# A change to a kernel

A Trainium2 kernel in raw Bass. Each change is traced through the code before it is run; then its result is given, and at the end why.

## The inputs

From the reference program:

~~~python
kernel_name = 'mk_adaln_attn_ffn_d1_seqx_r4_f3e687'
~~~

The reference program's inputs, by name, type and shape:

~~~text
x: float32 [4, 512, 512]
fside_BxSxS_0: float32 [4, 512, 512]
cond_512: float32 [4, 128]
L0_cond_w: float32 [512]
L0_cond_u: float32 [512]
L0_attn_Wq: float32 [512, 2048]
L0_attn_Wk: float32 [512, 2048]
L0_attn_Wv: float32 [512, 2048]
L0_attn_Wo: float32 [2048, 512]
L0_attn_betas: float32 [1, 16, 1, 128]
L0_cond2_w: float32 [512]
L0_cond2_u: float32 [512]
L0_ffn_W1: float32 [2048, 512]
L0_ffn_W2: float32 [512, 2048]
L0_ffn_W3: float32 [2048, 512]
~~~

## The kernel

This version passes the check below. Parts that the changes do not touch are left out, as marked.

~~~python
from contextlib import ExitStack
import concourse.bass as bass
from concourse import mybir
F32 = mybir.dt.float32
F32R = mybir.dt.float32r
ALU = mybir.AluOpType
ACT = mybir.ActivationFunctionType
AX_X = mybir.AxisListType.X
P = 128
NB = 4
T = 512
C = 512
NC = C // P
H = 16
SEG = 128
NSEG = T // SEG
NG = 8
NRING = 6
NSTAGE = 3
BG = 750
HID = 2048
SCALE = float(P) ** -0.5
RSQ = float(HID) ** -0.5
NEG = -3.0e38
PE, DV, AC, PL, SP = "tensor", "vector", "scalar", "gpsimd", "sync"
class Queues:
    def __init__(self, nc, ctx):
        self.nc, self.ctx = nc, ctx
        self.todo = {e: [] for e in (PE, DV, AC, PL, SP)}
        self.sems, self.count, self.seen = {}, {}, {}
        self.last = {}
    def step(self, name, by):
        if name not in self.sems:
            self.sems[name] = self.ctx.enter_context(self.nc.semaphore(name))
            self.count[name] = 0
        self.count[name] += by
        return name, self.count[name]
    def put(self, eng, waits, fn, name=None, by=1):
        need = []
        for n, v in waits:
            if self.seen.get((eng, n), 0) < v:
                self.seen[(eng, n)] = v
                need = [x for x in need if x[0] != n] + [(n, v)]
        mark = self.step(name, by) if name else None
        if mark:
            self.last[(eng, name)] = mark
        self.todo[eng].append((need, fn, name, by))
        return mark
    def dma(self, waits, out, in_, name):
        return self.put(SP, waits, lambda e: e.dma_start(out, in_), name, 16)
    def run(self, block):
        def program(todo):
            def body(e):
                for need, fn, name, by in todo:
                    for n, v in need:
                        e.wait_ge(self.sems[n], v)
                    if fn is None:
                        continue
                    ins = fn(e)
                    if name:
                        ins.then_inc(self.sems[name], by)
            return body
        block.tensor(program(self.todo[PE]))
        block.vector(program(self.todo[DV]))
        block.scalar(program(self.todo[AC]))
        block.gpsimd(program(self.todo[PL]))
        block.sync(program(self.todo[SP]))
def adaln_attn_ffn(nc, xT_d, fT_d, cond_d, wu_d, wq_d, wk_d, wv_d, wo_d, betas_d,
                   w1_d, w3_d, w2_d, ident_d, mask_d, had_d, out_d):
    beta_s = nc.dram_tensor("beta_s", [2, H, P], F32).ap()
    ratio_s = nc.dram_tensor("ratio_s", [NB, NC, P, T], F32).ap()
    x1_s = nc.dram_tensor("x1_s", [NB, P, NC, T], F32).ap()
    w2_s = nc.dram_tensor("w2_s", [8, P, 16, 64], F32).ap()
    with ExitStack() as ctx:
        Q = Queues(nc, ctx)
        def sb(stack, name, shape, dt=F32):
            return stack.enter_context(nc.sbuf_tensor(name, shape, dt))
        banks = {n: ctx.enter_context(nc.psum_tensor("ps" + n, [P, 512], F32))
# ... lines 79 to 82 left out
        wl = [sb(ctx, f"wl{i}", [P, 1024], F32R) for i in range(NRING)]
        stage = [sb(ctx, f"stage{i}", [P, 512]) for i in range(NSTAGE)]
        wu = sb(ctx, "wu", [P, 4, NC])
        ucut = sb(ctx, "ucut", [P, 2, NC])
# ... lines 87 to 91 left out
        EK, EKV, EU, EUV, NF, DF, ER, OY = (
            sb(two, n, [P, T]) for n in ("EK", "EKV", "EU", "EUV", "NF", "DF", "ER", "OY"))
        NBK = sb(two, "NBK", [P, T + 1])
        DBK = sb(two, "DBK", [P, T + 1])
        two.close()
        three = ExitStack()
        HA, HB, HO = (sb(three, n, [P, 1024]) for n in ("HA", "HB", "HO"))
        HH = sb(three, "HH", [P, 1024], F32R)
        HL = sb(three, "HL", [P, 1024], F32R)
# ... lines 101 to 107 left out
        sb(ctx, "pad", [P, 32])
        one = ExitStack()
        xb = sb(one, "xb", [P, NC, T])
        ah = sb(one, "ah", [P, 16, 256], F32R)
        al = sb(one, "al", [P, 16, 256], F32R)
        qT = sb(one, "qT", [P, 2, T])
        kT = sb(one, "kT", [P, 2, T])
        sq = sb(one, "sq", [P, 2, T])
        sk = sb(one, "sk", [P, 2, T])
        v = [sb(one, f"v{i}", [P, NSEG, 2, P + 1]) for i in range(2)]
        vs = sb(one, "vs", [P, NSEG, 2, P])
        S = sb(one, "S", [P, 2, T])
        pT = sb(one, "pT", [P, 2, T])
        kn = sb(one, "kn", [P, 2, 3, P])
        t2 = sb(one, "t2", [P, 2, 3, P])
        mem = sb(one, "mem", [P, 2, P + 1])
        mem0 = sb(one, "mem0", [P, P + 1])
        delta = sb(one, "delta", [P, 2, P + 1])
        bet = sb(one, "bet", [P, 256])
        omb = sb(one, "omb", [P, 256])
        etmp = sb(one, "etmp", [P, T])
        ident = sb(one, "ident", [P, P])
        mask = sb(one, "mask", [P, P])
        st = sb(one, "st", [P, 4, 2, NSEG])
        rz = sb(one, "rz", [P, 2, 2])
        one.close()
        x = sb(ctx, "x", [P, NB, NC, T])
        zh = yh + [sb(ctx, f"zh{i}", [P, NC, T], F32R) for i in (2, 3)]
        zl = yl + [sb(ctx, f"zl{i}", [P, NC, T], F32R) for i in (2, 3)]
        hh += [sb(ctx, "hh1", [P, 2, T], F32R)]
        hl += [sb(ctx, "hl1", [P, 2, T], F32R)]
        cb = S[:, 0, :]
        bt = S[0:H, 1, 0:P]
        m_wu = Q.dma([], wu[:, :, :], wu_d, "d_wu")
        m_cb = Q.dma([], cb, cond_d.to_broadcast([P, NB * P]), "d_cb")
        m_kx = {}
# ... lines 144 to 152 left out
        c1 = Q.put(DV, [m_cb], lambda e: e.tensor_reduce(
            tf[:, 0, :], cb.rearrange("p (b t) -> p b t", b=NB), AX_X, ALU.add), "v_c")
        e_t = Q.put(AC, [c1], lambda e: e.activation(tf[:, 1, :], tf[:, 0, :], ACT.Exp, scale=-1.0), "a_c")
        c1 = Q.put(DV, [e_t], lambda e: e.tensor_scalar_add(tf[:, 1, :], tf[:, 1, :], 1.0), "v_c")
        c1 = Q.put(DV, [c1], lambda e: e.reciprocal(tf[:, 0, :], tf[:, 1, :]), "v_c")
        c1 = Q.put(DV, [c1], lambda e: e.tensor_scalar(tf[:, 1, :], tf[:, 0, :], 0.5, 0.5, ALU.mult, ALU.add), "v_c")
        m_s = Q.put(DV, [c1], lambda e: e.tensor_scalar(tf[:, 2, :], tf[:, 0, :], 0.2, 0.8, ALU.mult, ALU.add), "v_c")
        for b in range(NB):
            m_dec = Q.put(DV, [c1, m_s, e_w], lambda e, b=b: e.tensor_scalar(
                dec[:, b, :, :], dec0[:, :, :], tf[:, 1, b:b + 1], None, ALU.mult), "v_c")
        m_cut = Q.put(DV, [m_wu], lambda e: e.tensor_scalar(
            ucut[:, :, :], wu[:, 1:4:2, :], -1.0, 30.0, ALU.mult, ALU.add), "v_c")
        m_nb0 = Q.put(DV, [], lambda e: e.memset(NBK[:, T:T + 1], 0.0), "v_c")
        m_nb0 = Q.put(DV, [], lambda e: e.memset(DBK[:, T:T + 1], 0.0), "v_c")
        def early_constants():
# ... lines 168 to 170 left out
            c = Q.put(DV, [c], lambda e: e.tensor_scalar(
                S[0:H, 1, 2 * P:3 * P], S[0:H, 1, P:2 * P], -1.0, 1.0, ALU.mult, ALU.add), "v_c")
            a = Q.dma([c], beta_s[0], S[0:H, 1, P:2 * P], "d_b0")
            b = Q.dma([c], beta_s[1], S[0:H, 1, 2 * P:3 * P], "d_b1")
# ... lines 175 to 179 left out
            return a, b, d
        order = [(g, b) for b in range(NB) for g in range(NG)]
        stream, windex = [], {}
        def streamed(k, g, key):
            windex[k, key] = len(stream)
            stream.append((k, g))
        for n in range(-1, len(order)):
            if n >= 0 and n % 4 == 0 and n > 0:
                for i in range(8):
                    streamed("o", i, (n - 1, i))
            if n + 1 < len(order):
                for k in "vkq":
                    streamed(k, order[n + 1][0], n + 1)
# ... lines 193 to 201 left out
        W = {"next": 0, "load": 0, "split": 0, "half": [], "ready": {}, "slot": {},
# ... lines 203 to 205 left out
        def load_halves():
            while W["load"] < 2 * len(stream) and W["load"] < W["split"] + NSTAGE:
# ... lines 208 to 219 left out
                W["load"] += 1
        def split_weights(limit=1):
            n = 0
            while W["next"] < len(stream) and n < limit:
                i = W["next"]
                k = stream[i][0]
                if not W["free"]:
                    return
                load_halves()
                if W["load"] < 2 * i + 2 and k == "2" and not m_w2s:
                    return
                slot, free = W["free"].pop(0)
                W["slot"][i] = slot
                marks = []
                for half in range(2):
                    s = (2 * i + half) % NSTAGE
                    m_in = W["half"][2 * i + half]
                    if k == "2":
                        hi = wh[slot][:, :].rearrange("p (a n d) -> p n a d", a=2, n=8)[:, 4 * half:4 * half + 4]
                        lo = wl[slot][:, :].rearrange("p (a n d) -> p n a d", a=2, n=8)[:, 4 * half:4 * half + 4]
                        raw = stage[s][:, :].rearrange("p (n a d) -> p n a d", n=4, a=2)
                    else:
                        hi = wh[slot][:, 512 * half:512 * half + 512]
                        lo = wl[slot][:, 512 * half:512 * half + 512]
                        raw = stage[s][:, :]
                    if k == "o":
                        a = Q.put(AC, [m_in] + free, lambda e, hi=hi, raw=raw: e.activation(hi, raw, ACT.Copy), "a_wh")
                    else:
                        a = Q.put(PL, [m_in] + free, lambda e, hi=hi, raw=raw: e.tensor_scalar(
                            hi, raw, 1.0, 0.0, ALU.mult, ALU.add), "p_wh")
                    p = Q.put(PL, [a, m_in] + free, lambda e, lo=lo, raw=raw, hi=hi: e.tensor_tensor(
                        lo, raw, hi, ALU.subtract), "p_wl")
                    stage_free[s] = [a, p]
                    marks += [a, p]
                    W["split"] += 1
                    load_halves()
                    if half == 0 and W["load"] < 2 * i + 2:
                        raise AssertionError("a weight's second half is not there")
                W["next"] = i + 1
                W["ready"][i] = marks
                n += 1
        bank_free = {n: [] for n in banks}
        def passes(bank, out, terms, waits, name, part=(0, 1), free=True):
            k, n = part
            if free and k == 0:
                waits = waits + bank_free[bank]
            pairs = [p for (lh, ll), (rh, rl) in terms for p in ((lh, rh), (lh, rl), (ll, rh))]
            first, end = k * len(pairs) // n, (k + 1) * len(pairs) // n
            for i in range(first, end):
                a, c = pairs[i]
                m = Q.put(PE, waits if i == first else [], lambda e, a=a, c=c, i=i: e.matmul(
                    out, a, c, start=(i == 0), stop=(i == len(pairs) - 1)), name if i == len(pairs) - 1 else None)
            return m
        y_ready = {}
        y_free = {0: [], 1: []}
        tiles = [(i, b, c) for i, b in ((0, 0), (0, 1), (1, 0), (0, 2), (1, 1), (0, 3), (1, 2), (1, 3)) for c in range(NC)]
        B = {"EK": [], "EU": [], "N": [], "kfree": {0: [], 1: []}, "ER": [], "OY": []}
        m_ratio = {}
        A = {n: {} for n in range(len(tiles) + 1)}
        firsts = [n for n, t in enumerate(tiles) if t[0] == 0]
        def k_load(n):
            if 2 <= n < len(tiles):
                _, b, c = tiles[n]
                m_kx[n] = Q.dma(B["kfree"][n % 2], kx[n % 2][:, :], fT_d[b, :, c, :], f"d_k{n % 2}")
        def er_load(n):
            if n in firsts and n > 0:
                _, b, c = tiles[n]
                m_er[n] = Q.dma(B["ER"], ER[:, :], xT_d[b, :, c, :], "d_er")
        def a_min(n):
            if n < len(tiles):
                k = kx[n % 2][:, :]
                A[n]["mn"] = Q.put(DV, [m_kx[n]] + B["EK"], lambda e: e.tensor_scalar(EK[:, :], k, 30.0, None, ALU.min), "v_sc")
        def a_exp(n):
            if n < len(tiles):
                A[n]["ek"] = Q.put(AC, [A[n]["mn"]], lambda e: e.activation(EK[:, :], EK[:, :], ACT.Exp), "a_ek")
        def a_mul(n):
            if n < len(tiles):
                k = kx[n % 2][:, :]
                A[n]["ekv"] = Q.put(PL, [A[n]["ek"]] + B["EK"], lambda e: e.tensor_tensor(EKV[:, :], EK[:, :], k, ALU.mult), "p_ekv")
        def b_min(n):
            if n < len(tiles):
                k, (i, b, c) = kx[n % 2][:, :], tiles[n]
                A[n]["mu"] = Q.put(DV, [m_kx[n], m_cut] + B["EU"], lambda e: e.tensor_scalar(
                    EU[:, :], k, ucut[:, i, c:c + 1], None, ALU.min), "v_sc")
        def b_exp(n):
            if n < len(tiles):
                i, b, c = tiles[n]
                A[n]["eu"] = Q.put(AC, [A[n]["mu"]], lambda e: e.activation(
                    EU[:, :], EU[:, :], ACT.Exp, bias=wu[:, 2 * i + 1, c:c + 1]), "a_eu")
        def b_mul(n):
            if n < len(tiles):
                k = kx[n % 2][:, :]
                A[n]["euv"] = Q.put(PL, [A[n]["eu"]] + B["EU"], lambda e: e.tensor_tensor(EUV[:, :], EU[:, :], k, ALU.mult), "p_euv")
                B["kfree"][n % 2] = [A[n]["euv"], A[n]["ekv"]]
        def e_exp(n):
            if n in firsts:
                A[n]["er"] = Q.put(AC, [m_er[n]], lambda e: e.activation(ER[:, :], ER[:, :], ACT.Exp, scale=-1.0), "a_er")
        def scan_steps(n):
# ... lines 318 to 320 left out
            M = {}
            after = ([f for f in firsts if f > n] or [None])[0]
            def s1():
                k_load(n + 2)
                M["nf"] = Q.put(DV, [A[n]["ekv"], m_dec] + B["N"], lambda e: e.tensor_tensor_scan(
                    NF[:, :], db, EKV[:, :], 0.0, ALU.mult, ALU.add), "v_sc")
            def s2():
                M["nb"] = Q.put(DV, [A[n]["ekv"]], lambda e: e.tensor_tensor_scan(
                    NBK[:, T - 1::-1], db, EKV[:, ::-1], 0.0, ALU.mult, ALU.add), "v_sc")
            def s3():
                M["df"] = Q.put(DV, [A[n]["ek"]], lambda e: e.tensor_tensor_scan(
                    DF[:, :], db, EK[:, :], 0.0, ALU.mult, ALU.add), "v_sc")
            def s4():
                M["db"] = Q.put(DV, [A[n]["ek"]], lambda e: e.tensor_tensor_scan(
                    DBK[:, T - 1::-1], db, EK[:, ::-1], 0.0, ALU.mult, ALU.add), "v_sc")
                B["EK"] = [M["db"]]
            def n1():
                M["n"] = Q.put(DV, [M["nb"], m_nb0], lambda e: e.scalar_tensor_tensor(
                    NF[:, :], NBK[:, 1:T + 1], d, NF[:, :], ALU.mult, ALU.add), "v_sc")
            def n2():
                M["n"] = Q.put(DV, [M["n"], A[n]["euv"]], lambda e: e.tensor_tensor(
                    NF[:, :], NF[:, :], EUV[:, :], ALU.add), "v_sc")
            def d1():
                M["d"] = Q.put(DV, [M["db"]], lambda e: e.scalar_tensor_tensor(
                    DF[:, :], DBK[:, 1:T + 1], d, DF[:, :], ALU.mult, ALU.add), "v_sc")
            def d2():
                M["d"] = Q.put(DV, [M["d"], A[n]["eu"]], lambda e: e.tensor_tensor(
                    DF[:, :], DF[:, :], EU[:, :], ALU.add), "v_sc")
                B["EU"] = [M["d"]]
            def d3():
                M["d"] = Q.put(DV, [M["d"]], lambda e: e.tensor_scalar(
                    DF[:, :], DF[:, :], 1e-8, None, ALU.max), "v_sc")
            def d4():
                if i == 0:
                    M["d"] = Q.put(DV, [M["d"], A[n]["er"]], lambda e: e.scalar_tensor_tensor(
                        DF[:, :], ER[:, :], 1.0, DF[:, :], ALU.add, ALU.mult), "v_sc")
                    B["ER"] = [M["d"]]
            def rc(j):
                M["r"] = Q.put(DV, [M["d"]], lambda e: e.reciprocal(
                    DBK[:, 128 * j:128 * j + 128], DF[:, 128 * j:128 * j + 128]), "v_sc")
                if j == 0 and i == 0 and after is not None:
                    er_load(after)
            def out():
                M["o"] = Q.put(DV, [M["r"]] + B["OY"], lambda e: e.scalar_tensor_tensor(
                    OY[:, :], NF[:, :], tf[:, 2, b:b + 1], DBK[:, 0:T], ALU.mult, ALU.mult), "v_sc")
                B["N"] = [M["o"]]
            def store():
                m = M["o"]
                if i == 0:
                    s = b % 2
                    free = y_free.get(b, [])
                    h = Q.put(AC, [m] + free, lambda e: e.activation(yh[s][:, c, :], OY[:, :], ACT.Copy), "a_yh")
                    l = Q.put(PL, [h, m] + free, lambda e: e.tensor_tensor(
                        yl[s][:, c, :], OY[:, :], yh[s][:, c, :], ALU.subtract), "p_yl")
                    y_ready.setdefault(b, []).extend([h, l])
                    B["OY"] = [l, h]
                else:
# ... lines 378 to 380 left out
            N = n + 1
# ... lines 382 to 386 left out
        def had_steps():
            M = {}
            def first():
                bar = [Q.last[DV, "v_sc"], Q.last[PL, "p_ekv"], Q.last[PL, "p_euv"], Q.last[AC, "a_eu"],
                       Q.last[AC, "a_ek"], Q.last[AC, "a_yh"], Q.last[AC, "a_er"], Q.last[SP, "d_rs"],
                       Q.last[PL, "p_yl"]]
                M["ha"] = bar
                M["out"] = bar
                M["hb"] = bar
                d = Q.dma(bar, hadf[:, :], had_d, "d_had")
                M["had"] = Q.put(AC, [d], lambda e: e.activation(had[:, :], hadf[:, :], ACT.Copy), "a_had")
                M["load"] = Q.dma(bar, HA[:, :], w2_d[0].rearrange("p a d -> p (a d)"), "d_h")
            def level(lv):
                w = 64 << lv
                a = [HA, HB][lv % 2][:, :].rearrange("p (x t w) -> p x t w", t=2, w=w)
                o = [HB, HA][lv % 2][:, :].rearrange("p (x t w) -> p x t w", t=2, w=w)
                waits = [M["load"]] if lv == 0 else [M["lv"]]
                if lv == 0:
                    waits = waits + M["hb"]
                Q.put(DV, waits, lambda e: e.tensor_tensor(
                    o[:, :, 0, :], a[:, :, 0, :], a[:, :, 1, :], ALU.add), "v_h")
                M["lv"] = Q.put(DV, [], lambda e: e.tensor_tensor(
                    o[:, :, 1, :], a[:, :, 0, :], a[:, :, 1, :], ALU.subtract), "v_h")
            def parts(n):
                M["hi"] = Q.put(AC, [M["lv"]] + M.get("pe", M["ha"]), lambda e: e.activation(HH[:, :], HA[:, :], ACT.Copy), "a_h")
                M["lo"] = Q.put(PL, [M["hi"]], lambda e: e.tensor_tensor(HL[:, :], HA[:, :], HH[:, :], ALU.subtract), "p_h")
                M["hb"] = [M["lo"]]
            def load(n):
                M["load"] = Q.dma([M["lo"], M["hi"]], HA[:, :], w2_d[n + 1].rearrange("p a d -> p (a d)"), "d_h")
            def mult(n, j):
                bank = next_g()
                bk = banks[bank]
                cut = slice(512 * j, 512 * j + 512)
                Q.put(PE, bank_free[bank] + [M["had"], M["hi"], M["lo"]], lambda e: e.matmul(
                    bk[:, :], had[:, :], HH[:, cut], start=True, stop=False))
                m = Q.put(PE, [], lambda e: e.matmul(
                    bk[:, :], had[:, :], HL[:, cut], start=False, stop=True), "pe_h")
                M["pe"] = [m]
                o = Q.put(AC, [m] + M["out"], lambda e: e.activation(
                    HO[:, cut], bk[:, :], ACT.Copy, scale=RSQ), "a_ho")
                bank_free[bank] = [o]
                M["ho"] = o
            def save(n):
                M["out"] = [Q.dma([M["ho"]], w2_s[n].rearrange("p a d -> p (a d)"), HO[:, :], "d_ho")]
                if n == 7:
                    m_w2s[:] = M["out"]
            steps = [(1000, first)]
            for n in range(8):
                steps += [(1250, lambda lv=lv: level(lv)) for lv in range(4)]
                steps += [(1000, lambda n=n: parts(n)), (1000, wait)]
                if n < 7:
                    steps += [(0, lambda n=n: load(n))]
                steps += [(0, None), (1000, lambda n=n: mult(n, 0)), (0, None), (1000, lambda n=n: mult(n, 1)),
                          (1000, wait), (0, lambda n=n: save(n))]
            return steps
        def wait():
            return
        gi = [0]
        def next_g():
            gi[0] += 1
            return f"G{gi[0] % 2}"
        background = []
        for n in range(len(tiles)):
            background += [(cost, fn, n) for cost, fn in scan_steps(n)]
        background += [(cost, fn, len(tiles)) for cost, fn in had_steps()]
        at = [0]
        whole = [False]
        def work(ns):
            while ns > 0 and at[0] < len(background):
                cost, fn, tile = background[at[0]]
                if tile < len(tiles) and tiles[tile][0] == 0 and tiles[tile][1] not in y_free:
                    return
                if tile > len(tiles) and tile - len(tiles) + 3 not in y_free:
                    return
                if fn is None and not whole[0]:
                    return
                at[0] += 1
                if fn is not None:
                    fn()
                ns -= cost
        def work_until(tile):
            while at[0] < len(background) and background[at[0]][2] <= tile:
                fn = background[at[0]][1]
                at[0] += 1
                if fn is not None:
                    fn()
        D = {}
        def kq(n, which, j, part):
            g, b = order[n]
            wi = windex[which, n]
            slot, ys = W["slot"][wi], b % 2
            if part == 0:
                D["bank"] = next_g()
            bank = D["bank"]
            terms = [((wh[slot][:, 256 * c + 128 * j:256 * c + 128 * j + 128],
                       wl[slot][:, 256 * c + 128 * j:256 * c + 128 * j + 128]),
                      (yh[ys][:, c, :], yl[ys][:, c, :])) for c in range(NC)]
            m = passes(bank, banks[bank][:, :], terms, W["ready"][wi] + y_ready[b], "pe_g", part=(part, 2))
            if part == 0:
                return
            if j == 1:
                W["free"].append((slot, [m]))
                if g == NG - 1 and which == "q":
                    y_free[b + 2] = [m]
            dst, sig = (qT, sq) if which == "q" else (kT, sk)
            a = Q.put(AC, [m] + D.get("scores", []), lambda e: e.activation(dst[:, j, :], banks[bank][:, :], ACT.Copy), "a_qk")
            bank_free[bank] = [a]
            D[which, j] = a
            p = Q.put(AC, [m] + D.get("etmp", []), lambda e: e.activation(
                etmp[:, :], banks[bank][:, :], ACT.Relu, scale=-1.0), "a_mn")
            bank_free[bank] = [p]
            x2 = Q.put(AC, [p], lambda e: e.activation(etmp[:, :], etmp[:, :], ACT.Exp, scale=-1.0), "a_e")
            old = D.get("am3" if which == "q" else "dk2", [])
            s = Q.put(DV, [x2, a] + old, lambda e: e.scalar_tensor_tensor(
                sig[:, j, :], dst[:, j, :], 1.0, etmp[:, :], ALU.add, ALU.max), "v_sg")
            D["etmp"] = [s]
            D["s" + which, j] = s
        def vv(n, half, part):
            g, b = order[n]
            wi = windex["v", n]
            slot, ys = W["slot"][wi], b % 2
            if part == 0:
                D["bank"] = next_g()
            bank = D["bank"]
            bk = banks[bank]
            t = 2 * half + part
            terms = [((yh[ys][:, c, 128 * t:128 * t + 128], yl[ys][:, c, 128 * t:128 * t + 128]),
                      (wh[slot][:, 256 * c:256 * c + 256], wl[slot][:, 256 * c:256 * c + 256])) for c in range(NC)]
            m = passes(bank, bk[:, 256 * part:256 * part + 256], terms, W["ready"][wi] + y_ready[b], "pe_g", free=(part == 0))
            if part == 0:
                return
            if half == 1:
                W["free"].append((slot, [m]))
            vt = v[n % 2]
            a = Q.put(AC, [m] + D.get(("u2", n - 2), []), lambda e: e.activation(
                vt[:, 2 * half:2 * half + 2, :, 0:P], bk[:, :].rearrange("p (t h d) -> p t h d", t=2, h=2), ACT.Copy), "a_v")
            bank_free[bank] = [a]
            D["v", n, half] = a
        def v_scaled(n):
            load_omb(n)
            vt = v[n % 2]
            for j in range(2):
                m = Q.put(PL, [D["v", n, 0], D["v", n, 1], D["omb"]] + D.get("pv", []), lambda e, j=j: e.tensor_tensor(
                    vs[:, :, j, :], vt[:, :, j, 0:P],
                    omb[:, 128 * j:128 * j + 128].rearrange("p (a d) -> p a d", a=1).to_broadcast([P, NSEG, P]),
                    ALU.mult), "p_vs")
            D["vs"] = m
        def load_omb(n):
            g = order[n][0]
            if True:
                w = [D["vs"]] if "vs" in D else []
                D["omb"] = Q.dma(w + [m_beta[1]], omb[:, :],
                                 beta_s[1, 2 * g:2 * g + 2, :].rearrange("(o h) d -> o (h d)", o=1).to_broadcast([P, 256]), "d_om")
        def load_bet(n):
            g = order[n][0]
            if True:
                w = D.get("t2_3", [])
                D["bet"] = Q.dma(w + [m_beta[0]], bet[:, :],
                                 beta_s[0, 2 * g:2 * g + 2, :].rearrange("(o h) d -> o (h d)", o=1).to_broadcast([P, 256]), "d_be")
        def wo(n, i):
            wi = windex["o", (n, i)]
            slot = W["slot"][wi]
            if i == 0:
                D["wo_banks"] = [next_g(), next_g()]
            for dc in range(NC):
                bank = D["wo_banks"][dc // 2]
                out = banks[bank][:, 256 * (dc % 2):256 * (dc % 2) + 256]
                pairs = []
                for jj in range(2):
                    lo = 512 * jj + 128 * dc
                    j = 2 * i + jj
                    pairs += [(wh[slot][:, lo:lo + 128], ah[:, j, :]), (wh[slot][:, lo:lo + 128], al[:, j, :]),
                              (wl[slot][:, lo:lo + 128], ah[:, j, :])]
                for k, (a, c) in enumerate(pairs):
                    start = i == 0 and k == 0 and dc % 2 == 0
                    stop = i == 7 and k == 5
                    w = (W["ready"][wi] + D["att"] + bank_free[bank]) if k == 0 else []
                    m = Q.put(PE, w, lambda e, a=a, c=c, out=out, start=start, stop=stop: e.matmul(
                        out, a, c, start=start, stop=stop, skip_group_check=True), "pe_o" if k == 5 else None)
                if i == 7 and dc % 2 == 1:
                    D["wo_done", dc // 2] = m
            W["free"].append((slot, [m]))
            if i < 7:
                return
            D["wo"] = [m]
            b, half = order[n][1], (n % 8) // 4
            for dc in range(NC):
                bank = D["wo_banks"][dc // 2]
                src_ = banks[bank][:, 256 * (dc % 2):256 * (dc % 2) + 256].rearrange("p (h s r) -> p h s r", h=8, s=4)
                dst = xb[:, dc, :].rearrange("p (s h r) -> p h s r", s=4, h=16)[:, 8 * half:8 * half + 8]
                a = Q.put(DV, [D["wo_done", dc // 2], m_xb[b]], lambda e, src_=src_, dst=dst: e.tensor_tensor(
                    dst, dst, src_, ALU.add), "v_x")
                bank_free[bank] = [a]
            if half == 1:
                def keep(dc):
                    m_x1[b] = Q.dma([a], x1_s[b, :, dc, :], xb[:, dc, :], "d_x1")
                def fetch(dc):
                    m_xb[b + 1] = Q.dma([m_x1[b]], xb[:, dc, :], xT_d[b + 1, :, dc, :], "d_xb")
                later.extend(lambda dc=dc: keep(dc) for dc in range(NC))
                if b + 1 < NB:
                    later.extend(lambda dc=dc: fetch(dc) for dc in range(NC))
                else:
                    while later:
                        later.pop(0)()
        m_x1 = {}
        later = []
        def seg(s):
            return slice(SEG * s, SEG * s + SEG)
# ... lines 595 to 623 left out
        def update(n, s):
            for j in range(2):
                bk = banks[f"Z{j}"]
                rhs = v[n % 2][:, 0, j, :] if s == 0 else delta[:, j, :]
                w = [D["kn", j], m_beta[2]] + ([D["v", n, 0]] if s == 0 else [D["delta", j]])
                m = Q.put(PE, w + bank_free[f"Z{j}"], lambda e, j=j, bk=bk, rhs=rhs: e.matmul(
                    bk[:, 258:387], kn[:, j, s, :], rhs, start=True, stop=True), "pe_u")
                prev = mem0[:, :] if s == 0 else mem[:, j, :]
                t = Q.put(DV, [m] + D.get("am", []) + D.get(("mem", j), []), lambda e, j=j, bk=bk, prev=prev: e.tensor_tensor(
                    mem[:, j, :], bk[:, 258:387], prev, ALU.add), "v_mem")
                bank_free[f"Z{j}"] = [t]
                D["mem", j] = [t]
            if s == 2:
                D["u2", n] = [m]
        def recall(n, s):
            for j in range(2):
# ... lines 640 to 650 left out
                if s < 3:
                    t = Q.put(DV, [r, D["v", n, 0], D["v", n, 1]], lambda e, j=j, bk=bk: e.scalar_tensor_tensor(
                        delta[:, j, 0:P], bk[:, 0:128], rz[:, j, 0:1], v[n % 2][:, s, j, 0:P], ALU.mult, ALU.subtract,
                        reverse1=True), "v_r")
                    D["delta", j] = t
                t = Q.put(DV, [r, D["bet"]], lambda e, j=j, bk=bk: e.scalar_tensor_tensor(
                    t2[:, j, s - 1, :], bk[:, 129:257], rz[:, j, 1:2], bet[:, 128 * j:128 * j + 128],
                    ALU.mult, ALU.mult), "v_r")
                bank_free[f"Z{j}"] = [t]
                D["rz", j] = [t]
                D["t2", j, s] = t
            D["am"] = [m]
            if s == 3:
                D["am3"] = [m]
                D["t2_3"] = [t]
            if s == 2:
                D["dk2"] = [m]
        def turn_p(n):
            for j in range(2):
                bk = banks[f"Y{j}"]
                for s in range(NSEG):
                    m = Q.put(PE, (D["exp", j] + [m_id] + bank_free[f"Y{j}"]) if s == 0 else [], lambda e, j=j, s=s, bk=bk: e.transpose(
                        bk[:, seg(s)], S[:, j, seg(s)], ident[:, :]), "pe_pt" if s == 3 else None)
                a = Q.put(AC, [m] + D.get("pv", []), lambda e, j=j, bk=bk: e.activation(
                    pT[:, j, :], bk[:, :], ACT.Copy), "a_pt")
                D["pT", j] = a
                D["p_read", j] = m
                bank_free[f"Y{j}"] = [a]
            D["rd"] = [Q.put(DV, D["exp", 1] + D["exp", 0], lambda e: e.reciprocal(
                st[:, 3, :, :], st[:, 2, :, :]), "v_rd")]
        def pv(n):
            for j in range(2):
                bk = banks[f"X{j}"]
                for s in range(NSEG):
                    m = Q.put(PE, ([D["pT", j], D["vs"]] + bank_free[f"X{j}"]) if s == 0 else [], lambda e, j=j, s=s, bk=bk: e.matmul(
                        bk[:, seg(s)], pT[:, j, seg(s)], vs[:, s, j, :], start=True, stop=True), "pe_pv" if s == 3 else None)
                D["ad", j] = m
            D["pv"] = [m]
        def join(n, s):
            for j in range(2):
# ... lines 691 to 695 left out
                else:
                    t = Q.put(DV, w + [D["t2", j, s]], lambda e, j=j, bk=bk: e.scalar_tensor_tensor(
                        S[:, j, seg(s)], bk[:, seg(s)], st[:, 3, j, s:s + 1], t2[:, j, s - 1, :],
                        ALU.mult, ALU.add), "v_at")
                bank_free[f"X{j}"] = [t]
                D["join", j] = t
        def turn_att(n):
            if n % 4 == 0:
                D["att"] = []
            for j in range(2):
                bk = banks[f"Y{j}"]
                for s in range(NSEG):
                    m = Q.put(PE, ([D["join", j]] + bank_free[f"Y{j}"]) if s == 0 else [], lambda e, j=j, s=s, bk=bk: e.transpose(
                        bk[:, seg(s)], S[:, j, seg(s)], ident[:, :]), "pe_at" if s == 3 else None)
                D["at"] = [m]
                h = 2 * (n % 4) + j
                turned = bk[:, :].rearrange("p (s j) -> p j s", j=16)
                hi, lo = ah[:, :, 32 * h:32 * h + 32], al[:, :, 32 * h:32 * h + 32]
                a = Q.put(AC, [m] + D.get("wo", []), lambda e, hi=hi, turned=turned: e.activation(hi, turned, ACT.Copy), "a_at")
                t = Q.put(DV, [a], lambda e, hi=hi, lo=lo, turned=turned: e.tensor_tensor(lo, turned, hi, ALU.subtract), "v_al")
                bank_free[f"Y{j}"] = [t]
                D["att"] = D["att"] + [a, t]
        z_ready = {}
        F = {}
        rt_free, sg_free = {}, {}
        def modulate(b, bar=None):
            z_ready[b] = []
            M = {}
            def load():
                if not rt_free:
                    w = [Q.last[PL, "p_h"], Q.last[DV, "v_h"], Q.last[AC, "a_ho"], Q.last[PE, "pe_h"],
                         Q.last[AC, "a_h"], Q.last[SP, "d_ho"]]
                    rt_free.update({i: w for i in range(2)})
                    sg_free.update({i: w for i in range(6)})
                for c in range(NC):
                    M["sg", c] = Q.dma(sg_free[c] + [m_x1[b]], sg[c][:, :], x1_s[b, :, c, :], f"d_sg{c}")
                for c in range(2):
                    ratio(c)
            def ratio(c):
                s = c % 2
                M["rt", c] = Q.dma(rt_free[s] + [m_ratio[b, c]], rt[s][:, :], ratio_s[b, c], f"d_rt{s}")
            def sigmoid():
                for c in range(NC):
                    M["a", c] = Q.put(AC, [M["sg", c]], lambda e, c=c: e.activation(
                        sg[c][:, :], sg[c][:, :], ACT.Sigmoid), "a_z")
            def times(c):
                s = c % 2
                M["t", c] = Q.put(DV, [M["a", c], M["rt", c]], lambda e: e.tensor_tensor(
                    sg[c][:, :], sg[c][:, :], rt[s][:, :], ALU.mult), "v_z")
                rt_free[s] = [M["t", c]]
                if c < 2:
                    ratio(c + 2)
            def parts(c):
                w = y_free[4 + b] if bar is None else bar
                h = Q.put(AC, [M["t", c]] + w, lambda e: e.activation(zh[b][:, c, :], sg[c][:, :], ACT.Copy), "a_z")
                l = Q.put(PL, [M["t", c], h] + w, lambda e: e.tensor_tensor(
                    zl[b][:, c, :], sg[c][:, :], zh[b][:, c, :], ALU.subtract), "p_z")
                sg_free[c] = [l, h]
                z_ready[b] += [h, l]
            return ([(1500, load), (1500, wait), (1500, wait), (1500, sigmoid), (1500, wait)]
                    + [(1000, lambda c=c: times(c)) for c in range(NC)],
                    [(800, lambda c=c: parts(c)) for c in range(NC)])
        background += [(cost, fn, len(tiles) + 1) for part in modulate(0) for cost, fn in part]
        background += [(cost, fn, len(tiles) + 2) for part in modulate(1) for cost, fn in part]
        ffn = [(g, b) for g in range(NG) for b in range(NB)]
        bar = []
        names = list(banks)
        bi = [0]
        def next_bank():
            bi[0] += 1
            return names[bi[0] % 8]
        sgi = [0]
        h_used = {0: [], 1: bar}
        U = {}
        def up_part(n, bank_of, j, k):
            g, b = ffn[n]
            last = n + 1 == len(ffn) or ffn[n + 1][0] != g
            wi = windex[k, g]
            slot = W["slot"][wi]
            U["bank", k] = bank_of()
            bk = banks[U["bank", k]]
            terms = [((wh[slot][:, 256 * c + 128 * j:256 * c + 128 * j + 128],
                       wl[slot][:, 256 * c + 128 * j:256 * c + 128 * j + 128]),
                      (zh[b][:, c, :], zl[b][:, c, :])) for c in range(NC)]
            U[k] = passes(U["bank", k], bk[:, :], terms, W["ready"][wi] + z_ready[b], "pe_g")
            if last and j == 1:
                W["free"].append((slot, [U[k]]))
            if k == "1":
                U["s"] = s = 4 + sgi[0] % 2 if n == 0 else sgi[0] % 6
                sgi[0] += 1
                t_ = sg[s]
                a = Q.put(AC, [U["1"]] + sg_free[s], lambda e: e.activation(t_[:, :], bk[:, :], ACT.Sigmoid), "a_f")
                U["t"] = Q.put(DV, [a], lambda e: e.tensor_tensor(t_[:, :], bk[:, :], t_[:, :], ALU.mult), "v_f")
                bank_free[U["bank", "1"]] = [U["t"]]
                return
            s = U["s"]
            t_ = sg[s]
            t = Q.put(DV, [U["t"], U["3"]], lambda e: e.tensor_tensor(t_[:, :], bk[:, :], t_[:, :], ALU.mult), "v_f")
            bank_free[U["bank", "3"]] = [t]
            o = n % 2
            h = Q.put(AC, [t] + h_used[o], lambda e: e.activation(hh[o][:, j, :], t_[:, :], ACT.Copy), "a_f")
            l = Q.put(PL, [h, t] + h_used[o], lambda e: e.tensor_tensor(
                hl[o][:, j, :], t_[:, :], hh[o][:, j, :], ALU.subtract), "p_f")
            sg_free[s] = [l, h]
            F.setdefault(n, []).extend([h, l])
        def up(n):
            for j in range(2):
                for k in "13":
                    up_part(n, next_bank, j, k)
                split_weights(1)
        a_min(0)
        b_min(0)
# ... lines 808 to 813 left out
        load_halves()
        work_until(0)
        split_weights(1)
        work_until(1)
        split_weights(1)
        work_until(2)
        split_weights(1)
        work_until(3)
        load_bet(0)
        for half in range(2):
            for part in range(2):
                vv(0, half, part)
        v_scaled(0)
        for which in "kq":
            for j in range(2):
                for part in range(2):
                    kq(0, which, j, part)
        split_weights(2)
        def now(steps):
            for _, fn in steps:
                fn()
        bg = BG
        ups = {"k00": (0, "1"), "k10": (0, "3"), "q00": (1, "1"), "q10": (1, "3")}
        def fill(n, what):
            if later:
                later.pop(0)()
            if n < len(order):
                if what[0] == "v":
                    vv(n, int(what[1]), int(what[2]))
                    if what == "v11":
                        D["vs_due"] = n
                else:
                    kq(n, what[0], int(what[1]), int(what[2]))
            elif what in ups:
                up_part(0, next_g, *ups[what])
            split_weights(1)
            whole[0] = what[-1] == "1" or n == len(order)
            work(bg)
            whole[0] = False
        for n in range(len(order)):
            nx = n + 1
            if nx < len(order):
                b = order[nx][1]
                if b not in y_ready or len(y_ready[b]) < 2 * NC:
                    work_until([i for i, t in enumerate(tiles) if t == (0, b, NC - 1)][0])
            burst = n % 4 == 0 and n > 0
            pieces = ["v00", "v01", "v10", "v11", "k00", "k01", "k10", "k11", "q00", "q01", "q10", "q11"]
            todo = [0]
            def between(k):
                if burst:
                    if todo[0] < 8:
                        wo(n - 1, todo[0])
                        todo[0] += 1
                        split_weights(1)
                        work(2 * bg)
                else:
                    for _ in range(k):
                        fill(nx, pieces[todo[0]])
                        todo[0] += 1
            if n > 0:
                load_bet(n)
            s1(n)
            between(1)
            update(n, 0)
            between(1)
            recall(n, 1)
            between(2)
            turn_p(n)
            update(n, 1)
            between(1)
            recall(n, 2)
            pv(n)
            join(n, 0)
            if nx < len(order) and not burst:
                v_scaled(nx)
            between(2)
            update(n, 2)
            join(n, 1)
            between(1)
            join(n, 2)
            recall(n, 3)
            join(n, 3)
            between(2)
            if burst:
                while todo[0] < 8:
                    between(1)
            turn_att(n)
            if burst:
                for p in pieces:
                    fill(nx, p)
                    if p == "v11" and nx < len(order):
                        v_scaled(nx)
            else:
                between(2)
            whole[0] = True
            work(bg)
            whole[0] = False
        for i in range(8):
            split_weights(1)
            wo(len(order) - 1, i)
            work(3 * bg)
            if i == 3:
                work_until(len(tiles) + 2)
                z2 = modulate(2, bar)
                now(z2[0])
        bar[:] = list(Q.last.values())
        split_weights(3)
        m_x = {}
        def load_x(b):
            m_x[b] = Q.dma(bar + [m_x1[b]], x[:, b, :, :], x1_s[b], f"d_xx{b}")
        def down(n):
            g, b = ffn[n]
            last = n + 1 == len(ffn) or ffn[n + 1][0] != g
            wi = windex["2", g]
            slot = W["slot"][wi]
            o = n % 2
            for dc in range(NC):
                bank = next_bank()
                terms = [((wh[slot][:, 512 * j + 128 * dc:512 * j + 128 * dc + 128],
                           wl[slot][:, 512 * j + 128 * dc:512 * j + 128 * dc + 128]),
                          (hh[o][:, j, :], hl[o][:, j, :])) for j in range(2)]
                m = passes(bank, banks[bank][:, :], terms, W["ready"][wi] + F[n], "pe_g")
                a = Q.put(DV, [m, m_x[b]], lambda e, bank=bank, dc=dc: e.tensor_tensor(
                    x[:, b, dc, :], x[:, b, dc, :], banks[bank][:, :], ALU.add), "v_x")
                bank_free[bank] = [a]
                if g == NG - 1:
                    outs.append(Q.dma([a], out_d[b, :, dc, :], x[:, b, dc, :], "d_out"))
            h_used[o] = [m]
            if last:
                W["free"].append((slot, [m]))
                split_weights(2)
        outs = []
        for n in range(len(ffn) + 1):
            if 0 < n < len(ffn):
                up(n)
            if n == 0:
                load_x(0)
                now(z2[1])
            if n == 1:
                z3 = modulate(3, bar)
                now(z3[0])
                now(z3[1])
                for b in (1, 2, 3):
                    load_x(b)
            if n > 0:
                down(n - 1)
        Q.put(SP, [outs[-1]], None)
        Q.run(ctx.enter_context(nc.Block()))
_OUT = (NB, P, NC, T)
def kernel(x, fside_BxSxS_0, cond_512, L0_cond_w, L0_cond_u, L0_attn_Wq, L0_attn_Wk, L0_attn_Wv, L0_attn_Wo,
           L0_attn_betas, L0_cond2_w, L0_cond2_u, L0_ffn_W1, L0_ffn_W2, L0_ffn_W3):
    import numpy as np
    import concourse.bacc as bacc
    from concourse.bass_utils import run_bass_kernel_spmd as run
    def fresh(a):
        return np.ascontiguousarray(a)
    def channels(a):
        a = np.asarray(a).reshape(NB, T, NC, P)
        return fresh(a.transpose(0, 3, 2, 1))
    def columns(w):
        a = np.asarray(w).reshape(NC, P, NG, 256)
        return fresh(a.transpose(2, 1, 0, 3)).reshape(NG, P, 2, 512)
    ident = np.eye(P, dtype=np.float32)
    mask = np.where(np.tril(np.ones((P, P), bool)), np.float32(0), np.float32(NEG)).astype(np.float32)
    had = np.ones((1, 1), np.float32)
    while had.shape[0] < P:
        had = np.block([[had, had], [had, -had]]).astype(np.float32)
    wo = fresh(np.asarray(L0_attn_Wo).reshape(NG, 2, P, C).transpose(0, 2, 1, 3))
# ... lines 982 to 992 left out
    args = [nc.dram_tensor("in_" + k, list(a.shape), F32, kind="ExternalInput").ap() for k, a in arrays.items()]
    args.append(nc.dram_tensor("out_0", list(_OUT), F32, kind="ExternalOutput").ap())
# ... lines 995 to 999 left out
~~~

## The check

Each version is built for the chip and then run in the instruction-level simulator with its race detector on. The run must end, and the outputs must be finite and agree with the reference within bounds. A version can fail by a data race, a semaphore race, a deadlock, NaN or inf, wrong values, a read of memory that it has not written, or a refusal by the build. The simulator fills memory that was never written with NaN and refuses most reads of bytes that still belong to an earlier tile.

## Change 1, to the kernel above

~~~diff
--- before.py
+++ after.py
@@ -16,8 +16,12 @@
 NSEG = T // SEG
 NG = 8
 NRING = 6
-NSTAGE = 3
+NSTAGE = 4
 BG = 750
+A = 800
+STEADY = [0, A, A, 0, A, A, 0, A, A, A, A, A]
+BURST = [A] * 8
+AFTER = 1200
 HID = 2048
 SCALE = float(P) ** -0.5
 RSQ = float(HID) ** -0.5
@@ -125,7 +129,7 @@
         delta = sb(one, "delta", [P, 2, P + 1])
         bet = sb(one, "bet", [P, 256])
         omb = sb(one, "omb", [P, 256])
-        etmp = sb(one, "etmp", [P, T])
+        etmps = [sb(one, f"etmp{i}", [P, T]) for i in range(2)]
         ident = sb(one, "ident", [P, P])
         mask = sb(one, "mask", [P, P])
         st = sb(one, "st", [P, 4, 2, NSEG])
@@ -471,6 +475,7 @@
                 if fn is not None:
                     fn()
         D = {}
+        behind = []
         def kq(n, which, j, part):
             g, b = order[n]
             wi = windex[which, n]
@@ -492,15 +497,18 @@
             a = Q.put(AC, [m] + D.get("scores", []), lambda e: e.activation(dst[:, j, :], banks[bank][:, :], ACT.Copy), "a_qk")
             bank_free[bank] = [a]
             D[which, j] = a
-            p = Q.put(AC, [m] + D.get("etmp", []), lambda e: e.activation(
+            etmp = etmps[j]
+            p = Q.put(AC, [m] + D.get(("etmp", j), []), lambda e: e.activation(
                 etmp[:, :], banks[bank][:, :], ACT.Relu, scale=-1.0), "a_mn")
             bank_free[bank] = [p]
             x2 = Q.put(AC, [p], lambda e: e.activation(etmp[:, :], etmp[:, :], ACT.Exp, scale=-1.0), "a_e")
-            old = D.get("am3" if which == "q" else "dk2", [])
-            s = Q.put(DV, [x2, a] + old, lambda e: e.scalar_tensor_tensor(
-                sig[:, j, :], dst[:, j, :], 1.0, etmp[:, :], ALU.add, ALU.max), "v_sg")
-            D["etmp"] = [s]
-            D["s" + which, j] = s
+            def sigma():
+                old = D.get("am3" if which == "q" else "dk2", [])
+                s = Q.put(DV, [x2, a] + old, lambda e: e.scalar_tensor_tensor(
+                    sig[:, j, :], dst[:, j, :], 1.0, etmp[:, :], ALU.add, ALU.max), "v_sg")
+                D["etmp", j] = [s]
+                D["s" + which, j] = s
+            behind.append(sigma)
         def vv(n, half, part):
             g, b = order[n]
             wi = windex["v", n]
@@ -712,9 +720,11 @@
                 turned = bk[:, :].rearrange("p (s j) -> p j s", j=16)
                 hi, lo = ah[:, :, 32 * h:32 * h + 32], al[:, :, 32 * h:32 * h + 32]
                 a = Q.put(AC, [m] + D.get("wo", []), lambda e, hi=hi, turned=turned: e.activation(hi, turned, ACT.Copy), "a_at")
-                t = Q.put(DV, [a], lambda e, hi=hi, lo=lo, turned=turned: e.tensor_tensor(lo, turned, hi, ALU.subtract), "v_al")
-                bank_free[f"Y{j}"] = [t]
-                D["att"] = D["att"] + [a, t]
+                def low(j=j, a=a, hi=hi, lo=lo, turned=turned):
+                    t = Q.put(DV, [a], lambda e: e.tensor_tensor(lo, turned, hi, ALU.subtract), "v_al")
+                    bank_free[f"Y{j}"] = [t]
+                    D["att"] = D["att"] + [a, t]
+                behind.append(low)
         z_ready = {}
         F = {}
         rt_free, sg_free = {}, {}
@@ -830,11 +840,13 @@
                     kq(0, which, j, part)
         split_weights(2)
         def now(steps):
-            for _, fn in steps:
+            for fn in steps:
                 fn()
         bg = BG
         ups = {"k00": (0, "1"), "k10": (0, "3"), "q00": (1, "1"), "q10": (1, "3")}
-        def fill(n, what):
+        def fill(n, what, ns):
+            due = behind[:]
+            behind.clear()
             if later:
                 later.pop(0)()
             if n < len(order):
@@ -848,8 +860,11 @@
                 up_part(0, next_g, *ups[what])
             split_weights(1)
             whole[0] = what[-1] == "1" or n == len(order)
-            work(bg)
+            work(ns)
             whole[0] = False
+            now(due)
+        now(behind)
+        behind.clear()
         for n in range(len(order)):
             nx = n + 1
             if nx < len(order):
@@ -862,13 +877,16 @@
             def between(k):
                 if burst:
                     if todo[0] < 8:
+                        due = behind[:]
+                        behind.clear()
                         wo(n - 1, todo[0])
+                        split_weights(1)
+                        work(BURST[todo[0]])
                         todo[0] += 1
-                        split_weights(1)
-                        work(2 * bg)
+                        now(due)
                 else:
                     for _ in range(k):
-                        fill(nx, pieces[todo[0]])
+                        fill(nx, pieces[todo[0]], STEADY[todo[0]])
                         todo[0] += 1
             if n > 0:
                 load_bet(n)
@@ -898,9 +916,13 @@
                 while todo[0] < 8:
                     between(1)
             turn_att(n)
-            if burst:
+            if n == len(order) - 1:
+                between(2)
+                now(behind)
+                behind.clear()
+            elif burst:
                 for p in pieces:
-                    fill(nx, p)
+                    fill(nx, p, AFTER)
                     if p == "v11" and nx < len(order):
                         v_scaled(nx)
             else:
@@ -915,7 +937,7 @@
             if i == 3:
                 work_until(len(tiles) + 2)
                 z2 = modulate(2, bar)
-                now(z2[0])
+                now(fn for _, fn in z2[0])
         bar[:] = list(Q.last.values())
         split_weights(3)
         m_x = {}
@@ -948,11 +970,11 @@
                 up(n)
             if n == 0:
                 load_x(0)
-                now(z2[1])
+                now(fn for _, fn in z2[1])
             if n == 1:
                 z3 = modulate(3, bar)
-                now(z3[0])
-                now(z3[1])
+                now(fn for _, fn in z3[0])
+                now(fn for _, fn in z3[1])
                 for b in (1, 2, 3):
                     load_x(b)
             if n > 0:
~~~

### Trace

1. Hunks in order.
 - Constants: `NSTAGE` 3→4 (one more `stage` tile, 2 KiB a partition), plus module names `A`, `STEADY`, `BURST`, `AFTER`.
 - `etmp` becomes `etmps[0..1]`, another 2 KiB.
 - `behind = []` is added.
 - `kq`: the scratch is `etmps[j]`, the wait key is `("etmp", j)`, and the DVE step that writes `sq`/`sk` becomes a closure `sigma` appended to `behind`.
 - `turn_att`: the DVE subtract into `al` becomes `low`, also deferred, together with `bank_free["Yj"]` and `D["att"]`.
 - `now` takes plain callables, and its later callers pass generators.
 - `fill` and `between` snapshot `behind`, do their piece, then run the snapshot, with new work budgets.
 - One flush `now(behind)` stands before the main loop, and one at the last n.

2. Names. `A = 800` is module level; the function has its own local `A = {n: {} ...}`, and `STEADY` and `BURST` are evaluated at import. No clash arises. `fill` has two call sites, both with three arguments. `low` binds `j, a, hi, lo, turned` as defaults, and `sigma` closes over the locals of one `kq` call. Late binding does no harm.

3. Stage ring of 4. `s = (2 * i + half) % NSTAGE` follows the constant. For i=0 the halves use 0 and 1; for i=1, 2 and 3; for i=2, 0 and 1 again. The loading side (`load_halves`) is left out, apart from its limit `W["split"] + NSTAGE`, so its buffer choice is not seen.

4. Space. Growth is 4 KiB a partition. Several tiles are declared in left-out lines (87 to 91, 101 to 107), so the total cannot be formed. No finding rests on it.

5. `low` in the steady case. Is a Y bank reused before its release is updated? After `turn_att(n)` come `fill` p10 and p11; p10 takes `due` with both `low`s and runs them at its end. Pieces use `next_g()` banks G0/G1 only. At n=3 the `low`s run in p10 of n=3, before `wo(3, 0)` in the burst of n=4 reads `D["att"]`. At n=31, `between(2)` runs them before the final `wo`. The write to `al` waits on `a`, which waits on `D["wo"]`. This place is in order.

6. `sigma` in a middle trip, n=1 preparing nx=2. Twelve pieces run. k01 (p5) queues sigma(k,0), which runs at the end of p6. k11 (p7) queues sigma(k,1), run at the end of p8. q01 (p9) queues sigma(q,0), run in p10. q11 (p11) queues sigma(q,1), run in the first `between(1)` of n=2, after `s1(2)`.
 When q01 at p9 asks for `D.get(("etmp", 0), [])`, it finds sigma(k,0) from p6. When q11 asks for key 1, it finds sigma(k,1) from p8. So the scratch is released properly in a steady trip.

7. Is qT or kT overwritten before a deferred sigma reads it? `a` for (k,0) of the next trip has no wait on DVE. ScalarE's queue is strict FIFO by the Trainium skill's PSUM page, and an earlier ScalarE instruction, p(q,0), waited on sigma(k,0). That wait has passed before the next `a` can start. Likewise p(k,j) waits on the last sigma(q,j) before the new `a(q,j)`. `s1` lies in left-out lines; whether it reads `sq` is not seen.

8. First trip, before the main loop. The code is
 `for which in "kq": for j in range(2): for part in range(2): kq(0, which, j, part)`
 followed by `split_weights(2)`, the definitions of `now` and `fill`, and only then `now(behind)`. These `kq` calls do not go through `fill`. Does anything run the k closures before the q calls? No line between them does: `behind` gathers four sigmas, (k,0), (k,1), (q,0), (q,1), before the first is put on a queue.

9. Follow `etmps[0]` by hand.
 - kq k, j=0: p writes `etmps[0]` (Relu, "a_mn" 1), x2 rewrites it (Exp, "a_e" 1). sigma(k,0) is only stored. `D["etmp", 0]` does not exist, because that assignment is inside `sigma`.
 - kq k, j=1: the same on `etmps[1]` ("a_e" 2).
 - kq q, j=0: p has waits `[m] + D.get(("etmp", 0), [])`, which is `[m] + []`. It writes `etmps[0]`, and x2 gives "a_e" 3.
 - kq q, j=1: the same on `etmps[1]` ("a_e" 4).
 - `now(behind)`: sigma(k,0) goes to DVE with waits `[x2, a]`, where x2 is "a_e" 1; it reads `etmps[0]` for `sk[:, 0]`.

10. Could another edge order that read before p(q,0)'s write? p(q,0) waits only on `m`, a PE mark from `passes`. Those matmuls wait on weights, `y_ready[0]` and `bank_free` of a G bank. In kq, `bank_free[bank]` is `[p]`, a ScalarE mark, never sigma. `a(q,0)` waits on `m` and `D["scores"]`, empty at trip 0. The sigma comes later in put order, so no earlier instruction can hold its mark. In the other direction, DVE waits for "a_e" ≥ 1, not 3, so the read may run before, during or after the q pass over the same 2 KiB.

11. Is it covered by the old form? There `D["etmp"] = [s]` was set inside `kq`, so each next p waited on the preceding DVE read. The diff removed that wait for this prologue. `etmps[1]` has the same fault with sigma(k,1) against kq q, j=1. If ScalarE goes first, `sk` would also hold exp(min(q,0)) parts, so values would be wrong too.

12. Work budgets. Steady calls fall from 13 to 9 nonzero plus the end one; bursts grow. `up_part(0, ...)` at n=31 needs `modulate(0)` finished in the background. The step costs in `scan_steps` are left out, so the margin cannot be computed; it stays a lesser risk.

13. Weighing. The unordered pair in step 9 is present in the instruction streams on every schedule: a ScalarE write of `etmps[0]` against a DVE read of it, with no semaphore between. It occurs in the prologue, ahead of any budget shortfall, and puts are in topological order, so no deadlock comes first. The race detector is expected to report it.

Verdict before the run: it fails with a data race (chance of passing: 4 in 100).

### Result

The version failed with a data race.

~~~text
RaceCondition: Single-core race (core 0)
WRITE(etmp0) without proper synchronization with prior op READ(etmp0) which is DVE instruction #91, but this WRITE is only synchronized with DVE instructions through #90.
Prior Instruction I-10829 : DVE TensorScalarPtr wait:S[a_qk]>=1 out=[dt.float32@sk_set:[[1024, 128], [1, 512]]] in=[dt.float32@kT_set:[[1024, 128], [1, 512]], 1, dt.float32@etmp0_set:[[512, 128], [1, 512]]] op0=AluOpType.add reverse0=False op1=AluOpType.max reverse1=False apply_transpose=False is_tensor_scalar_addr=False is_scalar_tensor_tensor=True is_tensor_tensor_scan=False negate_second_output=False  update:S[v_sg]++1
Current Instruction I-15604 : ACT Activation out=[dt.float32@etmp0_set:[[512, 128], [1, 512]]] in=[dt.float32@psG1_set:[[512, 128], [1, 512]], 0, -1, 0] func=ActivationFunctionType.Relu  update:S[a_mn]++1
~~~

## Trying a fix

Steps 8 to 10 found this. DVE #91 waits on `a_qk` ≥ 1, so it is `sigma` of (k,0), reading `etmp0` for `sk`. The unguarded `ACT Activation` Relu from `psG1` is (q,0) overwriting it, synchronized only through DVE #90. Both k closures must be queued before any q call.

~~~diff
--- before.py
+++ after.py
@@ -839,4 +839,6 @@
                 for part in range(2):
                     kq(0, which, j, part)
+            while behind:
+                behind.pop(0)()
         split_weights(2)
         def now(steps):
~~~

With `D["etmp", 0]` and `D["etmp", 1]` set after the two k calls, each q Relu waits for the DVE read of its own scratch. The marks already exist, so no cycle arises, and space is unchanged. Steady, burst and last trips already drain each closure before its key is asked for. What remains is the smaller work budget before `up_part(0, ...)` and the left-out `load_halves` and `s1`; either could hide a second fault, but a pass is the likelier outcome. Chance of passing: 76 in 100.

The patched version passed the check.

The run confirms that draining `behind` inside the prologue removes the race and that no second fault shows; the patched version was not run on a chip. The patch cures the fault and keeps the deferral in the main loop. "Both k closures must be queued before any q call" is too strong: (k,1) is needed only before q j=1. The prologue's later `now(behind)` finds an empty list and could go. No run tested the left-out lines' part alone.

## Why change 1 failed

An overwrite by one engine must be ordered after another engine's earlier read of the same bytes. That rule comes from the message and the code's own wait lists. Before the change, `D["etmp"] = [s]` was set inside `kq`, so the next Relu took the DVE mark even in the prologue, where no `fill` runs. A chip could be harmed too: the Trainium skill's architecture page says engines order only through semaphores and calls unsynced access a real hazard.

The trace in hindsight. Steps 8 to 10 decided it. Step 12 is false in "bursts grow": a burst went from 8×1500 + 12×750 = 21000 to 8×800 + 12×1200 = 20800, leaving out the unchanged `work(bg)` at the end. Its steady count, 13 calls to 9 plus one, holds. Step 7's "has no wait on DVE" rests on `D["scores"]`, which is set in left-out lines. The `etmps[1]` twin in step 11 is not named by the message; the patched version's `behind.pop(0)()` closes it as well. Step 12's doubt about `modulate(0)` did not come true: the patched version passed with the new budgets unchanged. How much margin is left still cannot be counted from the printed lines.

To carry over. When a step that also records a buffer's release mark is deferred into a list, check every call site, prologues outside the draining loop included, for a second use of the buffer before the list is drained.
